# A change to a kernel

A Trainium2 kernel in raw Bass. Each change is traced through the code before it is run; then its result is given, and at the end why.

## The inputs

The reference program's inputs, by name, type and shape:

~~~text
L0_attn_x: float32 [4, 1024, 128]
L0_attn_wq: float32 [128, 32]
L0_attn_bq: float32 [32]
L0_attn_wqc: float32 [32, 0]
L0_attn_bqc: float32 [0]
L0_attn_wqr: float32 [128, 128]
L0_attn_bqr: float32 [128]
L0_attn_wkv: float32 [128, 32]
L0_attn_bkv: float32 [32]
L0_attn_wkr: float32 [128, 128]
L0_attn_bkr: float32 [128]
L0_attn_wkc: float32 [32, 0]
L0_attn_bkc: float32 [0]
L0_attn_wv: float32 [32, 128]
L0_attn_bv: float32 [128]
L0_attn_wo: float32 [128, 128]
L0_attn_bo: float32 [128]
L0_ffn_ln_scale: float32 [128]
L0_ffn_ln_bias: float32 [128]
L0_ffn_gate_w: float32 [8, 128]
L0_ffn_Wg: float32 [8, 128, 256]
L0_ffn_Wu: float32 [8, 128, 256]
L0_ffn_Wd: float32 [8, 256, 128]
L0_ffn_sWg: float32 [128, 256]
L0_ffn_sWu: float32 [128, 256]
L0_ffn_sWd: float32 [256, 128]
~~~

## The kernel

This version passes the check below. Parts that the changes do not touch are left out, as marked.

~~~python
from contextlib import ExitStack
import numpy as np
import concourse.bass as bass
from concourse import mybir
F32 = mybir.dt.float32
F32R = mybir.dt.float32r
BF16 = mybir.dt.bfloat16
I32 = mybir.dt.int32
ALU = mybir.AluOpType
ACT = mybir.ActivationFunctionType
AX_X = mybir.AxisListType.X
P = 128
B, S, E = 4, 1024, 128
H, HD = 16, 8
# ... lines 15 to 19 left out
CT = 512
NT = CT // P
CHUNKS = B * S // CT
PAIRS = CHUNKS // 2
GH = 4
NG = H // GH
G = B * NG
QT = S // P
VW = HD + 1
ROWS = 9 * HD
MROWS = ROWS + 3
KROWS = 96
PAIR_OF_ONES = float(np.array([0x3F803F80], np.uint32).view(np.float32)[0])
DMA = 16
# ... lines 34 to 47 left out
def wait(eng, sem, value):
    if value > 0:
        eng.wait_ge(sem, value)
STEPS = [
# ... lines 52 to 62 left out
NS = len(STEPS)
HALF0 = 3
PTN = 4
LAG = 2
# ... lines 67 to 98 stand in the diff
FULL_AT = (G - 2, 34)
EARLY_TILES = 24
# ... lines 101 to 106 left out
UNITS = [(q, 0, PAIR_T) for q in range(PAIRS)]
def chunks_of(u):
    q, lo, hi = UNITS[u]
# ... lines 110 to 127 left out
        for slot, items in enumerate(wide_items(g)):
# ... lines 129 to 135 left out
WIDE = wide_order()
def used_after(kind, g, which):
    return next(n + 1 for _, _, k, gg, w, n in WIDE if (k, gg, w) == (kind, g, which))
def block_kernel(nc, x_d, wq_d, wqs_d, bq_d, wk_d, wks_d, bk_d, wkv_d, bkv_d, wv_d, bv_d, wo_d, bo_d,
# ... lines 140 to 142 left out
    vd = nc.dram_tensor("v_ones", (B, P, QT, H * VW), F32, kind="Internal").ap()
# ... lines 144 to 150 left out
    with ExitStack() as top:
        ps = top.enter_context(nc.psum_tensor("ps", [P, 8, CT], F32))
        psw = ps[:, :, :].rearrange("p b n -> p (b n)")
        def sb(stack, name, shape, dt=F32):
            return stack.enter_context(nc.sbuf_tensor(name, shape, dt))
        def sem(stack, name):
            return stack.enter_context(nc.semaphore(name))
# ... lines 158 to 166 left out
        identb = sb(top, "identb", [P, P], BF16)
        neghalf = sb(top, "neghalf", [P, NT])
        RING = 3
# ... lines 170 to 175 stand in the diff
        mask = sb(top, "mask", [P, S])
        unread = x1[:].rearrange("p h t e -> p h (t e)").bitcast(BF16)
# ... lines 178 to 200 stand in the diff
        def fill_rows(sp, a, r, lo, hi, value):
            return sp.dma_start(a[lo:hi, r].rearrange("p h s -> p (h s)").bitcast(F32), const_d[value].partition_broadcast(hi - lo))
        def scores_for_max(pe, odd, g, which):
            hh, tiles = MAX_ITEMS[which]
            for qi, col in tiles:
                width = P * (qi + 1)
# ... lines 207 to 213 stand in the diff
            hh, tiles = MAX_ITEMS[which]
            wait(dve, wide_used, n - 1)
            for qi, col in tiles:
                width = P * (qi + 1)
                last = nc.vector.tensor_tensor_reduce(
                    out=unread[:, odd, col:col + width], in0=psw[:, 2 * CT * odd + col:2 * CT * odd + col + width],
# ... lines 220 to 225 stand in the diff
            last.then_inc(steps, 1)
            dve.wait_ge(steps, base + 1)
# ... lines 228 to 230 left out
            dve.wait_ge(steps, base + 2)
            nc.vector.tensor_scalar_add(ve, mv[:, :, 1], EPS).then_inc(steps, 1)
        with ExitStack() as one:
# ... lines 234 to 275 left out
            v_ready = sem(one, "v_ready")
            v_ok = sem(one, "v_ok")
            stored = [sem(one, f"stored{p}") for p in range(2)]
            NSTORE = 7
            GROUP0_AT = CHUNKS - 4
            FILL_AT = [1, 2, 3]
# ... lines 282 to 286 left out
            def _(sp):
# ... lines 288 to 292 left out
                def store(j, p):
                    c = 2 * j + p
                    at = slice(p * CT, (p + 1) * CT)
                    sp.wait_ge(v_ok, c + 1)
                    qb, kb, vb = qd[j], kd[j], vd[j]
                    sp.dma_start(vb[:, NT * p:NT * p + NT, :], v_st[:, p]).then_inc(stored[p], DMA)
                    sp.wait_ge(low_ok, 2 * c + 2)
                    for i in range(3):
# ... lines 301 to 319 stand in the diff
            def _(pool):
                nc.gpsimd.memset(neghalf[:], -0.5)
                nc.gpsimd.memset(identf[:], 0.0)
                nc.gpsimd.memset(identb[:], 0.0)
                nc.gpsimd.memset(v_st[:], 1.0).then_inc(ones_ok, 1)
                pool.wait_ge(ones_ok, 1)
                for m in (identf, identb):
                    last = nc.gpsimd.affine_select(out=m[:], in_=m[:], compare_op=ALU.not_equal, fill=1.0, base=0,
                                                   pattern=[[-1, P]], channel_multiplier=1)
                last.then_inc(ident_ok, 1)
                nc.gpsimd.memset(mask[:], 0.0).then_inc(mask_ok, 1)
                pool.wait_ge(mask_ok, 1)
                nc.gpsimd.affine_select(out=mask[:, S - P:], in_=mask[:, S - P:], compare_op=ALU.is_ge, fill=NEG, base=0,
                                        pattern=[[-1, P]], channel_multiplier=1).then_inc(mask_ok, 1)
# ... lines 334 to 359 left out
                for j in range(PAIRS):
                    pair(j)
# ... lines 362 to 367 stand in the diff
                                 (w_qs[:], wqs_d), (w_k[:], wk_d), (w_ks[:], wks_d), (cols[:, 2:4], bk_d),
                                 (w_v[0:DC, :], wv_d), (w_v[DC:DC + 1, :], bv_d)):
                    act.dma_start(dst, src).then_inc(w_in, DMA)
                def keep_xT(c, p):
                    act.wait_ge(xT_ready, c + 1)
                    wait(act, proj, 5 * (c - 1))
                    act.activation(xnT[:, p], ps[:, B_XT], ACT.Copy).then_inc(xT_ok, 1)
# ... lines 375 to 389 left out
                def part_mid(c, p, i):
                    act.wait_ge(rest_ok, 2 * c + i + 1)
                    act.activation(parts[:, p, i, 1], rest[:, p, i], ACT.Copy).then_inc(mid_ok, 1)
                def pair(j):
                    for p in range(2):
                        c = 2 * j + p
                        act.wait_ge(proj, 5 * c + 1)
                        wait(act, v_ready, c - 1)
# ... lines 398 to 404 left out
                        wait(act, stored[p], DMA * NSTORE * j)
                        for i in range(2):
# ... lines 407 to 411 left out
                            if i == 0:
                                act.wait_ge(v_ready, c + 1)
                                act.activation(v_st[:, p].rearrange("p t (h w) -> p (t h) w", w=VW)[:, :, 0:HD],
                                               ps[:, B_V].rearrange("p (th w) -> p th w", w=HD), ACT.Copy).then_inc(v_ok, 1)
                        if exists(c + 2, CHUNKS):
                            normalize_act(c + 2, p)
                for j in range(PAIRS):
# ... lines 419 to 424 stand in the diff
                    c = 2 * j + p
                    dve.wait_ge(x_ok[p], DMA * (j + 1))
                    ln_stats(dve, ln, 3 * c, x1[:, p], st1[:, p], mv1[:, p], ve1[:, p])
                def normalize(c, p):
                    dve.wait_ge(rstd_ok, c + 1)
                    nc.vector.scalar_tensor_tensor(nb1[:, p], mv1[:, p, :, 0], -1.0, rstd1[:, p], ALU.mult,
                                                   ALU.mult).then_inc(nb_ok, 1)
                    for t in range(BY_DVE):
                        last = nc.vector.tensor_scalar(x1[:, p, t], x1[:, p, t], mv1[:, p, t, 0:1], rstd1[:, p, t:t + 1],
                                                       ALU.subtract, ALU.mult)
# ... lines 435 to 442 left out
                def pair(j):
                    for p in range(2):
# ... lines 445 to 447 left out
                        for i in range(4):
                            dst, table = ((direct[:, p, i // 2], cos), (ps[:, 1 + i], sin))[i % 2]
                            dve.wait_ge(proj, 5 * c + 2 + i)
                            nc.vector.scalar_tensor_tensor(dst, ps[:, 1 + i], cols[:, i:i + 1],
                                                           table[:, at], ALU.add, ALU.mult).then_inc(rope, 1)
                            if i % 2:
                                dve.wait_ge(rope, 4 * c + i + 1)
                                nc.vector.tensor_tensor(direct[:, p, i // 2], direct[:, p, i // 2],
                                                        ps[:, 1 + i], ALU.add).then_inc(added, 1)
# ... lines 457 to 460 left out
                                    normalize(c + 2, p)
                for j in range(PAIRS):
# ... lines 463 to 471 stand in the diff
                    pe.wait_ge(xn_ok, c + 1)
                    pe.wait_ge(xn_act, c + 1)
# ... lines 474 to 481 left out
                def pair(j):
                    for p in range(2):
# ... lines 484 to 500 left out
                        last.then_inc(v_ready, 1)
                for j in range(PAIRS):
                    pair(j)
# ... lines 504 to 512 stand in the diff
        xfT = sb(top, "rows_turned", [P, 2, CT])
        xs = sb(top, "rows", [P, 2, 2, NT, XW])
# ... lines 515 to 606 left out
        def row_scale(pool, u):
            _, lo, hi = UNITS[u]
# ... lines 609 to 634 left out
        def keep_at(act, c, bank):
            act.wait_ge(at_turned, c + 1)
            wait(act, projected, c - 1)
            act.activation(x1T[:, c % 2], ps[:, bank], ACT.Copy).then_inc(at_kept, 1)
        def keep_proj(act, c, bank):
            act.wait_ge(projected, c + 1)
            act.activation(at_of(c).rearrange("p t e -> p (t e)"), ps[:, bank], ACT.Copy).then_inc(proj_kept, 1)
        def keep_xf(act, c, bank):
# ... lines 643 to 645 left out
            act.activation(xfT[:, c % 2], ps[:, bank], ACT.Copy).then_inc(xfT_ok, 1)
        def exps(act, u):
            _, lo, hi = UNITS[u]
            act.wait_ge(rt, RT * u + R1)
            act.activation(ex[:, lo:hi], lg[:, lo:hi], ACT.Exp).then_inc(ex_ok, 1)
        def prepare(dve, part):
# ... lines 652 to 662 left out
            elif part == 4:
                v.tensor_scalar(gate_s[:], gate[:], cols[:, 4:5], None, ALU.mult).then_inc(set_up, 1)
# ... lines 665 to 690 left out
        def shift(dve, k, c):
            dve.wait_ge(rstd_ok[k], c + 1)
            v.scalar_tensor_tensor(nb[:, k, c], mv[:, k, c, :, 0], -1.0, rstd[:, k, c], ALU.mult,
                                   ALU.mult).then_inc(shifted[k], 1)
# ... lines 695 to 702 left out
        def row_var_of(dve, u, part):
            _, lo, hi = UNITS[u]
            of = chunks_of(u)
            a = rr2[:, 0, lo:hi].rearrange("p (c t) -> p c t", t=NT)
            if part == 0:
                dve.wait_ge(rstd_ok[1], of.stop)
                wait(dve, row_root, u)
                v.tensor_tensor(a, rstd[:, 1, of], rstd[:, 1, of], ALU.mult).then_inc(row_var, 1)
            elif part == 1:
                dve.wait_ge(row_var, 3 * u + 1)
                v.tensor_tensor(a, a, mv[:, 1, of, :, 1], ALU.mult).then_inc(row_var, 1)
# ... lines 714 to 721 left out
        def scaled(dve, c, bank):
# ... lines 723 to 725 left out
            v.tensor_tensor(lg[:, i], ps[:, bank, c % 2 * NT * NE:(c % 2 + 1) * NT * NE].rearrange("p (t e) -> p t e", e=NE),
                            rr2[:, 1, i].unsqueeze(2).to_broadcast([P, NT, NE]), ALU.mult).then_inc(lg_ok, 1)
        def route1(dve, u, part):
            _, lo, hi = UNITS[u]
            n, l = RT * u, lg[:, lo:hi]
            if part == 0:
                dve.wait_ge(lg_ok, chunks_of(u).stop)
                v.tensor_tensor(l, l, base_lg[:].unsqueeze(1).to_broadcast([P, hi - lo, NE]), ALU.add).then_inc(rt, 1)
# ... lines 734 to 739 left out
        def route2(dve, u, part):
# ... lines 741 to 747 left out
            elif part == 1:
                dve.wait_ge(rt, n + 2)
                v.tensor_tensor(pr[:, i], ex[:, i], each(sc[:, 1, i]), ALU.mult).then_inc(rt, 1)
                dve.wait_ge(rt, n + 3)
                v.reduce_max(sc[:, 2, i], pr[:, i], AX_X).then_inc(rt, 1)
            elif part == 2:
# ... lines 754 to 756 left out
                v.tensor_tensor(tmp[:, i], tmp[:, i], rank[:, i], ALU.mult).then_inc(rt, 1)
# ... lines 758 to 762 left out
            elif part == 4:
                dve.wait_ge(rt, n + 8)
                v.scalar_tensor_tensor(pr[:, i], oh[:, 0, i], -2.0, pr[:, i], ALU.mult, ALU.add).then_inc(rt, 1)
                dve.wait_ge(rt, n + 9)
                v.reduce_max(sc[:, 4, i], pr[:, i], AX_X).then_inc(rt, 1)
            elif part == 5:
# ... lines 769 to 771 left out
                v.tensor_tensor(tmp[:, i], tmp[:, i], rank[:, i], ALU.mult).then_inc(rt, 1)
# ... lines 773 to 777 left out
            elif part == 7:
                dve.wait_ge(rt, n + 14)
                v.tensor_tensor(oh_b[:, q % 2, i], oh[:, 0, i], oh[:, 1, i], ALU.add).then_inc(rt, 1)
                dve.wait_ge(rt, n + 15)
                v.reduce_sum(sc[:, 6], oh_b[:, q % 2, i].rearrange("p t e -> p e t"), AX_X).then_inc(rt, 1)
            elif part == 8:
                dve.wait_ge(rt, n + 16)
                v.tensor_tensor(seen[:, u + 1], seen[:, u], sc[:, 6], ALU.add).then_inc(rt, 1)
                v.tensor_tensor(sc[:, 7, i], sc[:, 2, i], sc[:, 4, i], ALU.add).then_inc(rt, 1)
# ... lines 787 to 791 left out
            elif part == 10:
# ... lines 793 to 795 left out
                for k in range(2):
                    v.tensor_tensor(xs[:, lo // NT:hi // NT, k, :, COL_W],
                                    sc[:, 2 + 2 * k, i].rearrange("p (c t) -> p c t", t=NT),
                                    sc[:, 7, i].rearrange("p (c t) -> p c t", t=NT), ALU.mult).then_inc(rt, 1)
        R2_PARTS = 11
        def route3(dve, u, bank, at=0):
            _, lo, hi = UNITS[u]
            dve.wait_ge(ranked, u + 1)
            v.tensor_tensor(pr[:, lo:hi], ps[:, bank, at:at + (hi - lo) * NE].rearrange("p (t e) -> p t e", e=NE), region[:, lo:hi],
                            ALU.add).then_inc(rt, 1)
        def places(dve, u):
# ... lines 807 to 809 left out
            v.tensor_tensor(tmp[:, i], oh[:, 0, i], pr[:, i], ALU.mult).then_inc(rt, 1)
            v.tensor_tensor(ex[:, i], oh[:, 1, i], pr[:, i], ALU.mult).then_inc(rt, 1)
# ... lines 812 to 815 left out
        def turn_at(pe, c, bank):
            pe.wait_ge(wide_used, used_after("out", NG * (c // 2 + 1) - 1, c % 2))
# ... lines 818 to 844 left out
        def ranks(pe, u, bank, at=0):
# ... lines 846 to 855 left out
            nc.tensor.matmul(ps[:, bank, at:at + n].rearrange("p (t e) -> p t e", e=NE), ones_b[:],
                             seen[:, u].unsqueeze(1).to_broadcast([P, hi - lo, NE]),
# ... lines 858 to 876 stand in the diff
            TILE_RING = 9
            ring_words = 4 * CT
            q_words, k_words = (a[:].rearrange("p r h s -> p (r h s)").bitcast(F32) for a in (q_space, k_space))
            qw, kw = ([a[:, r * ring_words:(r + 1) * ring_words] for r in range(RING)] for a in (q_words, k_words))
# ... lines 881 to 1000 left out
            def hi(act, c):
# ... lines 1002 to 1008 left out
                act.activation(x_hi[:, c % 2], rows_of(c), ACT.Copy).then_inc(hi_ok, 1)
# ... lines 1010 to 1014 left out
            def get_y(eng, c, k):
                rows = slice(TOKENS * k + CT * c, TOKENS * k + CT * (c + 1))
                eng.dma_start(y_in(c)[:, k], y_d[rows].rearrange("(p t) e -> p t e", p=P)).then_inc(y_got[c], DMA)
# ... lines 1018 to 1020 left out
            def sync_behind(sp):
# ... lines 1022 to 1034 left out
                def tiles_to_row(of, a, n):
                    for dst, i in ((w_at, 0), (row_at, 1)):
                        sp.dma_start(dst[0:1, a:a + n], of[0:n, i:i + 1]).then_inc(tiles_in, DMA)
# ... lines 1038 to 1042 left out
                sp.wait_ge(pv_done, NS * G)
# ... lines 1044 to 1065 left out
                for p in range(2):
                    sp.wait_ge(sent[p], scattered(PAIRS))
# ... lines 1068 to 1092 left out
                for p in range(2):
                    sp.wait_ge(y_out[p], DMA * PAIRS)
# ... lines 1095 to 1125 left out
            def scalar_behind(act):
# ... lines 1127 to 1132 left out
                def keep_shared(c):
                    act.wait_ge(sh_down, c + 1)
                    act.activation(shared(c).rearrange("p t e -> p (t e)"), ps[:, B_DOWN],
                                   ACT.Copy).then_inc(sh_kept, 1)
# ... lines 1137 to 1216 left out
            def vector_behind(dve):
# ... lines 1218 to 1263 left out
                def total():
# ... lines 1265 to 1361 left out
                def destination(q):
# ... lines 1363 to 1366 left out
                    v.scalar_tensor_tensor(dump[:, r], xt[:, r, :, COL_ID], float(PICKS), tab[:, T_DUMP + 2 * q:T_DUMP + 2 * q + 2],
                                           ALU.is_ge, ALU.mult).then_inc(dump_ok, 1)
                    dve.wait_ge(dump_ok, q + 1)
                    v.tensor_tensor(to[:, r], dump[:, r], xt[:, r, :, COL_ID], ALU.add).then_inc(to_ok, 1)
                def tile_h(q):
# ... lines 1372 to 1374 left out
                    v.tensor_tensor(hu[:, q % 2].rearrange("p (i n) -> p i n", i=2),
                                    gs[:, q % 2].rearrange("p (i n) -> p i n", i=2), ps[:, b:b + 2, INTER:],
                                    ALU.mult).then_inc(h_ok, 1)
# ... lines 1378 to 1381 left out
                def out_row(c):
# ... lines 1383 to 1385 left out
                    v.tensor_tensor(yo[:, c % 2], yn[:, c % 2], x_mid(c), ALU.add).then_inc(yo_ok, 1)
# ... lines 1387 to 1443 left out
            def tensor_behind(pe, item):
# ... lines 1445 to 1483 left out
                pe.wait_ge(exp_ok, GH * NS * G)
# ... lines 1485 to 1487 left out
                pe.wait_ge(wide_used, ALL_WIDE)
                pe.wait_ge(proj_kept, A + 1)
                turn_at(pe, Z, B_ROWS[1])
                pe.wait_ge(oT_ok, 2 * G)
# ... lines 1492 to 1587 left out
                down(FRONT)
                gate_up(FRONT + 1, 1)
# ... lines 1590 to 1597 stand in the diff
            def bank_of(p):
                return 2 * (p % 2)
            @block.sync
            def _(sp):
# ... lines 1602 to 1620 stand in the diff
                def side(g, slot):
                    q, r = side_pair(g), g % NG
# ... lines 1623 to 1629 left out
                    if (g, slot) in XF_BACK:
                        c = XF_BACK.index((g, slot))
                        begun(g, slot)
                        if c == 0:
                            sp.wait_ge(pv_done, NS * (G - 2))
# ... lines 1635 to 1641 left out
                    for i in range(2):
# ... lines 1643 to 1648 left out
                        if (r, slot) == (2, 26 + 4 * i):
                            copy_rows(sp, c)
# ... lines 1651 to 1684 stand in the diff
                        root(pool, 0, 2 * q)
                        root(pool, 0, 2 * q + 1)
# ... lines 1687 to 1693 left out
                    if q >= 1 and r in (0, 1) and 1 <= s < NS - 1 or g == G - 1 and s >= 2:
                        pool.wait_ge(exp_ok, GH * NS * g + GH * (s + 1))
                    if q >= 0 and r == 3 and g < G - 1 and s >= NS - 2:
                        scatter(pool, q, s - (NS - 2))
                    if q >= 1 and r == 0 and 1 <= s < NS - 1:
# ... lines 1699 to 1701 left out
                    if g == G - 1 and s >= 2:
                        for i in ([0], [1], [2, 3], [4, 5], [6, 7], [8], [9], [10])[s - 2]:
# ... lines 1704 to 1722 stand in the diff
            def _(act):
                def keep_out(g, half):
                    act.wait_ge(pv_done, NS * g + (HALF0, NS)[half])
                    if g > 0:
                        act.wait_ge(wide_used, used_after("out", g - 1, half))
                    act.activation(oT[:, half], ps[:, B_O + half], ACT.Copy).then_inc(oT_ok, 1)
# ... lines 1729 to 1751 left out
                for g in range(G):
                    for s in range(NS):
                        width = sum(n for _, _, n, _ in STEPS[s][1])
                        wait(act, pv_done, NS * g + s - PTN + 1)
                        for hh in range(GH):
                            n = GH * NS * g + GH * s + hh
                            act.wait_ge(score_ready, n + 1)
                            act.activation(expT[:, (NS * g + s) % PTN, hh, 0:width], ps[:, B_S + hh % 2, 0:width],
                                           ACT.Exp, scale=SCALE).then_inc(exp_ok, 1)
                            side(g, GH * s + hh)
                        if s == LAG and g > 0:
                            keep_out(g - 1, 1)
                        if s == HALF0 + LAG:
                            keep_out(g, 0)
                keep_out(G - 1, 1)
# ... lines 1767 to 1773 stand in the diff
                        scaled(dve, 2 * g, bank_of(p))
                    elif kind == "logits1":
                        scaled(dve, 2 * g + 1, bank_of(p))
                    elif kind == "ranks":
                        route3(dve, g, bank_of(p))
                    elif kind == "base":
                        keep_base(dve, bank_of(p))
                    elif kind == "full":
                        dve.wait_ge(full_ok, 1)
                        v.tensor_copy(counts[:, 0], ps[:, bank_of(p), 0:NE]).then_inc(full_ok, 1)
                    elif kind == "max":
                        dve.wait_ge(wide_ready, n + 1)
                        if which == 0:
# ... lines 1787 to 1797 stand in the diff
                        v.reciprocal(rsum[:, which], o[:, :, HD]).then_inc(recip_ok, 1)
                        dve.wait_ge(recip_ok, 2 * g + which + 1)
                        wait(dve, mid_ok, 2 * (g // NG) - 2)
                        to_rows = at_all[:, g // NG % 2, which, :, g % NG * GH * HD:(g % NG + 1) * GH * HD]
                        v.tensor_tensor(to_rows.rearrange("p t (h d) -> p t h d", d=HD),
                                        o[:, :, 0:HD].rearrange("p (t h) d -> p t h d", h=GH),
                                        rsum[:, which].rearrange("p (t h) -> p t h", h=GH).unsqueeze(3).to_broadcast([P, NT, GH, HD]),
                                        ALU.mult).then_inc(wide_used, 1)
# ... lines 1806 to 1870 left out
                def early_table(part):
                    k = kcol[:]
                    if part == 0:
# ... lines 1874 to 1876 left out
                        v.tensor_scalar(full_n[:], counts[:, 0], 1.0 / P, 1.0 / (2 * P) - 0.5, ALU.mult, ALU.add).then_inc(table1, 1)
                        dve.wait_ge(table1, 2)
                        v.tensor_scalar_add(full_n[:], full_n[:], ROUND).then_inc(table1, 1)
                    elif part == 1:
# ... lines 1881 to 1883 left out
                        v.tensor_tensor(tri1[:], upto_of, full_n[:].unsqueeze(1).to_broadcast([P, NE, NE]),
                                        ALU.mult).then_inc(table1, 1)
# ... lines 1886 to 1890 left out
                    elif part == 3:
                        dve.wait_ge(table1, 7)
                        v.reduce_sum(at1[:, 0:1], le1[:, 0], AX_X).then_inc(table1, 1)
                        v.tensor_tensor(le1[:, 1], le1[:, 0], full_n[:], ALU.mult).then_inc(table1, 1)
                    elif part == 4:
                        dve.wait_ge(table1, 8)
                        v.tensor_scalar(tiles1[:, 0:1], at1[:, 0:1], float(NE - 1), 2.0 * INTER, ALU.min, ALU.mult).then_inc(table1, 1)
                        dve.wait_ge(table1, 9)
                        v.reduce_sum(at1[:, 1:2], le1[:, 1], AX_X).then_inc(table1, 1)
                        v.scalar_tensor_tensor(at1[:, 2:3], at1[:, 0:1], float(REGION // P), k, ALU.mult, ALU.add).then_inc(table1, 1)
                    elif part == 5:
# ... lines 1902 to 1904 left out
                        v.tensor_scalar(tiles1[:, 1:2], at1[:, 3:4], float(P), None, ALU.mult).then_inc(table1, 1)
# ... lines 1906 to 1913 left out
                def halve(dve, e):
                    if e == 0:
                        dve.wait_ge(late_in, DMA * LATE)
# ... lines 1917 to 1925 stand in the diff
                        side(g, slot)
                        for p, _, at, *rest in items:
                            if at == slot:
                                item(p, *rest)
# ... lines 1930 to 1932 left out
                item(len(WIDE) - 1, *WIDE[-1][2:])
                vector_behind(dve)
            @block.tensor
            def _(pe):
                def reuse(p):
                    _, _, kind, g, _, n = WIDE[p - 2]
                    if n is not None:
                        pe.wait_ge(wide_used, n + 1)
# ... lines 1941 to 1956 left out
                def item(p, kind, g, which, n):
                    odd = p % 2
                    reuse(p)
                    if kind in ("turn0", "turn1"):
                        turn_at(pe, 2 * g + int(kind[-1]), bank_of(p))
                    elif kind in ("project0", "project1"):
                        project(pe, 2 * g + int(kind[-1]), bank_of(p))
                    elif kind in ("xf0", "xf1"):
                        turn_xf(pe, 2 * g + int(kind[-1]), bank_of(p))
                    elif kind == "logits0":
                        logits(pe, 2 * g, bank_of(p))
                    elif kind == "logits1":
                        logits(pe, 2 * g + 1, bank_of(p))
                    elif kind == "ranks":
                        ranks(pe, g, bank_of(p))
                    elif kind == "full":
                        pe.wait_ge(rt, RT * (EARLY_PAIRS - 1) + R1 + 17)
                        nc.tensor.matmul(ps[:, bank_of(p), 0:NE], ones_b[:], seen[:, EARLY_PAIRS], start=True,
                                         stop=True).then_inc(full_ok, 1)
                    elif kind == "base":
                        pe.wait_ge(set_up, 8)
                        nc.tensor.matmul(ps[:, bank_of(p), 0:NE], lnb_all[:], gate[:], start=True,
                                         stop=True).then_inc(base_ok, 1)
                    elif kind == "max":
                        if which == 0:
# ... lines 1982 to 1991 stand in the diff
                            last = nc.tensor.transpose(ps[:, 2 * odd, t * P:(t + 1) * P], oT[:, which, t::NT],
                                                       identf[:])
                        last.then_inc(wide_ready, 1)
                def product(g, s, part):
                    half, segs = STEPS[s]
                    first, end = s in (0, HALF0), s in (HALF0 - 1, NS - 1)
                    if part == 0:
                        pe.wait_ge(exp_ok, GH * NS * g + GH * (s + 1))
                        if DIAGS[s]:
                            pe.wait_ge(masked, NDIAG * g + DIAG_UNTIL[s])
                        if first:
                            wait(pe, oT_ok, 2 * (g - 1) + half + 1)
                    pieces = [(kt, q0 + o, min(CT // 2, n - o), col + o) for kt, q0, n, col in segs
                              for o in range(0, n, CT // 2)]
                    cut = (len(pieces) + 1) // 2
                    for i, (kt, q0, n, col) in list(enumerate(pieces))[slice(0, cut) if part == 0 else slice(cut, None)]:
                        at = q0 - CT * half
                        for hh in range(GH):
                            last = nc.tensor.matmul(
                                ps[32 * hh:32 * hh + VW, B_O + half, at:at + n], vr[:, g % RING, kt, hh * VW:(hh + 1) * VW],
                                expT[:, (NS * g + s) % PTN, hh, col:col + n], start=first and i == 0,
                                stop=end and i == len(pieces) - 1)
                    if part == (len(pieces) > 1):
                        last.then_inc(pv_done, 1)
                def product_behind(g, s, part):
                    if s >= LAG:
# ... lines 2018 to 2039 stand in the diff
                                    item(p, *rest)
                            if hh % 2:
                                product_behind(g, s, hh // 2)
                for s in range(NS - LAG, NS):
                    for part in range(2):
                        product(G - 1, s, part)
                tensor_behind(pe, item)
# ... lines 2047 to 2082 left out
~~~

## The check

Each version is built for the chip and then run in the instruction-level simulator with its race detector on. The run must end, and the outputs must be finite and agree with the reference within bounds. A version can fail by a data race, a semaphore race, a deadlock, NaN or inf, wrong values, a read of memory that it has not written, or a refusal by the build. The simulator fills memory that was never written with NaN and refuses most reads of bytes that still belong to an earlier tile.

## Change 1, to the kernel above

~~~diff
--- before.py
+++ after.py
@@ -67,32 +67,40 @@
 DIAGS = [[col for kt, q0, n, col in segs if q0 == kt * P] for _, segs in STEPS]
 DIAG_UNTIL = [sum(len(d) for d in DIAGS[:s + 1]) for s in range(NS)]
 NDIAG = DIAG_UNTIL[-1]
-HEAD_ITEMS = [[(7, 0)], [(3, 0), (0, CT)], [(6, 0)], [(2, 0), (1, CT)], [(5, 0)], [(4, 0)]]
-MAX_ITEMS = [(hh, tiles) for hh in range(GH) for tiles in HEAD_ITEMS]
+FIRST_ITEMS = [[(3, 0), (0, CT)], [(2, 0), (1, CT)]]
+SECOND_ITEMS = [[(7, 0)], [(6, 0)], [(5, 0)], [(4, 0)]]
+MAX_ITEMS = [(hh, tiles) for part in (FIRST_ITEMS, SECOND_ITEMS) for hh in range(GH) for tiles in part]
 NM = len(MAX_ITEMS)
-EARLY = 8
-IN_ONE = 18
+NM0 = GH * len(FIRST_ITEMS)
+OWN_FROM = NM0 + 8
 def wide_items(g):
+    def maxima_of(off, a, b):
+        return [("max", off, i) for i in range(a, b)]
     if g == -1:
-        seq = [("max", 1, i) for i in range(NM)]
-        return [seq[:IN_ONE + 1] + [("neg", 1, 0)] + seq[IN_ONE + 1:] + [("neg", 1, 1)]]
-    nxt = [("max", 1, i) for i in range(0 if g == 0 else EARLY, NM)] if g + 1 < G else []
-    neg = [("neg", 1, 0), ("neg", 1, 1)] if g + 1 < G else []
-    early = [("max", 2, i) for i in range(EARLY)] if g + 2 < G else []
-    prev = [("out", -1, 1)] if g > 0 else []
+        return [maxima_of(1, 0, NM0 + 2) + [("neg", 1, 0)] + maxima_of(1, NM0 + 2, OWN_FROM)]
+    more = g + 1 < G
+    slots = [[] for _ in range(GH * NS)]
     if g == 0:
-        seq = nxt[:17] + neg[:1] + nxt[17:22] + [("out", 0, 0)] + nxt[22:] + early[:4] + neg[1:] + early[4:]
+        for i, item in enumerate(maxima_of(0, OWN_FROM, NM)):
+            slots[i // 2].append(item)
+        begin, lead = (NM - OWN_FROM) // 2, 2
     else:
-        seq = nxt[:11] + prev + neg[:1] + nxt[11:] + early[:1] + [("out", 0, 0)] + early[1:4] + neg[1:] + early[4:]
-    slots, at = [[] for _ in range(GH * NS)], 0
-    for i, item in enumerate(seq):
-        at = max(at, i * (GH * NS - 1) // max(N_ITEMS, len(seq)))
+        begin, lead = 0, 4
+    seq = maxima_of(1, 0, lead if more else 0) + [("neg", 0, 1)] + maxima_of(1, lead, NM0 + 4 if more else lead)
+    seq += [("out", -1, 1)] if g > 0 else []
+    seq += (maxima_of(1, NM0 + 4, NM0 + 6) + [("neg", 1, 0)] + maxima_of(1, NM0 + 6, NM0 + 10)) if more else []
+    seq += [("out", 0, 0)] + (maxima_of(1, NM0 + 10, NM) if more else [])
+    costs = [{"max": 6 if which < NM0 else 8, "neg": 2, "out": 8}[kind] for kind, _, which in seq]
+    total, at, sofar = max(sum(costs), 200), begin, 0
+    for item, cost in zip(seq, costs):
+        at = max(at, begin + sofar * (GH * NS - 1 - begin) // total)
         if item[0] == "out":
             at = max(at, GH * (LAG + 2 + (0 if item[2] else HALF0 - 1)))
+        if item[:2] == ("neg", 0):
+            at = max(at, begin + 5 if begin == 0 else begin + 2)
         slots[at].append(item)
+        sofar += cost
     return slots
-N_FIRST = NM + 2
-N_ITEMS = NM + 2 + 2
 SIDE = {"turn0": (0, 17), "turn1": (0, 20), "project0": (0, 24), "project1": (0, 27),
         "xf0": (2, 22), "xf1": (2, 25), "logits0": (2, 28), "logits1": (2, 31), "ranks": (3, 27)}
 BASE_AT = (NG - 1, 30)
@@ -170,6 +178,7 @@
         x1 = sb(top, "x_in", [P, 2, NT, E])
         q_space = sb(top, "q_space", [P, RING, GH, S], BF16)
         qr = q_space[0:KROWS]
+        qv = qr.rearrange("p r h s -> p r (h s)").rearrange("p r (f h t) -> p r f h t", f=2, h=GH)
         k_space = sb(top, "k_space", [P, RING, GH, S], BF16)
         kr = k_space[0:KROWS]
         vr = sb(top, "vr", [P, RING, QT, GH * VW])
@@ -178,23 +187,33 @@
         mx = sb(top, "mx", [P, 2, GH * QT])
         wide_ready = sem(top, "wide_ready")
         wide_used = sem(top, "wide_used")
-        IN_DMAS = 10
+        left = sb(top, "left", [P, 2, GH * QT // 2])
+        negs = sb(top, "negs", [P, 2, 2, 3, GH, QT // 2], BF16)
+        negT = sb(top, "negT", [3 * GH * QT // 2, 2, P], BF16)
+        zeroed = sem(top, "zeroed")
+        split = sem(top, "split")
+        neg_in = [[sem(top, f"neg_in{r}_{f}") for f in range(2)] for r in range(RING)]
+        B_S, B_O = 4, 6
+        IN_DMAS = 13
         group_in = [sem(top, f"group_in{r}") for r in range(RING)]
         rows_in = sem(top, "rows_in")
         mask_ok = sem(top, "mask_ok")
         late_in = sem(top, "late_in")
         ident_ok = sem(top, "ident_ok")
         LATE = 10
-        def load_group(sp, g, pieces=range(4)):
+        def load_group(sp, g, pieces=range(5)):
             b, hg, r = g // NG, g % NG, g % RING
             qg, kg = (a[b, hg * GH:(hg + 1) * GH].rearrange("h s d t -> (s d) h t") for a in (qd, kd))
             for i in pieces:
                 if i == 3:
-                    sp.dma_start(vr[:, r], vd[b][:, :, hg * GH * VW:(hg + 1) * GH * VW]).then_inc(group_in[r], DMA)
                     fill_rows(sp, qr, r, ROWS, MROWS, 0).then_inc(group_in[r], DMA)
                     continue
+                if i == 4:
+                    sp.dma_start(vr[:, r], vd[b][:, :, hg * GH * VW:(hg + 1) * GH * VW]).then_inc(group_in[r], DMA)
+                    continue
                 row, end = 3 * HD * i, 3 * HD * (i + 1)
-                sp.dma_start(qr[row:end, r], qg).then_inc(group_in[r], DMA)
+                for f in range(2):
+                    sp.dma_start(qv[row:end, r, f], qg[:, :, CT * f:CT * (f + 1)]).then_inc(group_in[r], DMA)
                 sp.dma_start(kr[row:end - i * HD, r], kg[i * HD:]).then_inc(group_in[r], DMA)
                 if i:
                     sp.dma_start(kr[end - i * HD:end, r], kg[0:i * HD]).then_inc(group_in[r], DMA)
@@ -207,7 +226,7 @@
                 for lo in range(0, width, CT):
                     hi = min(width, lo + CT)
                     at = 2 * CT * odd + col
-                    last = nc.tensor.matmul(psw[:, at + lo:at + hi], qr[:, g % RING, hh, qi * P:(qi + 1) * P],
+                    last = nc.tensor.matmul(psw[:, at + lo:at + hi], qv[:, g % RING, qi // NT, hh, P * (qi % NT):P * (qi % NT + 1)],
                                             kr[:, g % RING, hh, lo:hi], start=True, stop=True)
             last.then_inc(wide_ready, 1)
         def maxima(dve, n, odd, g, which):
@@ -220,6 +239,34 @@
                     in1=mask[:, S - width:], scale=1.0, scalar=NEG, op0=ALU.add, op1=ALU.max,
                     accum_out=mx[:, g % 2, QT * hh + qi:QT * hh + qi + 1])
             last.then_inc(wide_used, 1)
+        def split_neg(pool, g, f):
+            pool.wait_ge(wide_used, used_after("max", g, (NM0, NM)[f] - 1))
+            base = 10 * g + 5 * f
+            n = [negs[:, g % 2, f, s] for s in range(3)]
+            m = mx[:, g % 2].rearrange("p (h q) -> p h q", q=QT)[:, :, QT // 2 * f:QT // 2 * (f + 1)]
+            l = left[:, f].rearrange("p (h q) -> p h q", q=QT // 2)
+            nc.gpsimd.tensor_scalar(n[0], m, -1.0, None, ALU.mult).then_inc(split, 1)
+            pool.wait_ge(split, base + 1)
+            nc.gpsimd.tensor_tensor(l, m, n[0], ALU.add).then_inc(split, 1)
+            pool.wait_ge(split, base + 2)
+            nc.gpsimd.tensor_scalar(n[1], l, -1.0, None, ALU.mult).then_inc(split, 1)
+            pool.wait_ge(split, base + 3)
+            nc.gpsimd.tensor_tensor(l, l, n[1], ALU.add).then_inc(split, 1)
+            pool.wait_ge(split, base + 4)
+            nc.gpsimd.tensor_scalar(n[2], l, -1.0, None, ALU.mult).then_inc(split, 1)
+        def turn_neg(pe, odd, g, f):
+            pe.wait_ge(split, 10 * g + 5 * (f + 1))
+            nc.tensor.transpose(psw[0:3 * GH * QT // 2, 2 * CT * odd:2 * CT * odd + P // 2].bitcast(BF16),
+                                negs[:, g % 2, f].rearrange("p s h q -> p (s h q)"), identb[:]).then_inc(wide_ready, 1)
+        def keep_neg(dve, n, odd, g, f):
+            dve.wait_ge(wide_ready, n + 1)
+            if g > 0:
+                dve.wait_ge(neg_in[(g - 1) % RING][f], DMA * ((g - 1) // RING + 1))
+            nc.vector.tensor_copy(negT[:, f, :], psw[0:3 * GH * QT // 2, 2 * CT * odd:2 * CT * odd + P // 2]
+                                  .bitcast(BF16)).then_inc(wide_used, 1)
+        def place_neg(eng, g, f):
+            eng.wait_ge(wide_used, used_after("neg", g, f))
+            eng.dma_start(qv[ROWS:MROWS, g % RING, f].rearrange("p h t -> p (h t)"), negT[:, f, :]).then_inc(neg_in[g % RING][f], DMA)
         def ln_stats(dve, steps, base, src, st, mv, ve):
             for t in range(NT):
                 last = nc.vector.bn_stats(st[:, t, :], src[:, t, :])
@@ -301,19 +348,21 @@
                         for which, dst in enumerate((qb, kb)):
                             sp.dma_start(dst[:, i, :, at], parts[:, p, which, i]).then_inc(stored[p], DMA)
                 for c in range(1, CHUNKS):
+                    if c == GROUP0_AT:
+                        sp.wait_ge(rows_in, DMA * 2 * RING)
+                        for i in range(2):
+                            sp.wait_ge(stored[i], DMA * NSTORE)
+                    if 0 <= c - GROUP0_AT < 3:
+                        load_group(sp, 0, ([4, 0], [1], [2])[c - GROUP0_AT])
                     store((c - 1) // 2, (c - 1) % 2)
+                    if c == 1:
+                        load_group(sp, 0, [3])
                     if c in FILL_AT:
                         r = FILL_AT.index(c)
                         fill_rows(sp, kr, r, ROWS, KROWS, 1).then_inc(rows_in, DMA)
                         fill_rows(sp, qr, r, MROWS, KROWS, 0).then_inc(rows_in, DMA)
-                    if c == GROUP0_AT:
-                        sp.wait_ge(rows_in, DMA * 2 * RING)
-                        for i in range(2):
-                            sp.wait_ge(stored[i], DMA * NSTORE)
-                    if c >= GROUP0_AT:
-                        load_group(sp, 0, [c - GROUP0_AT])
+                store(PAIRS - 1, 1)
                 load_group(sp, 1)
-                store(PAIRS - 1, 1)
                 for p in range(2):
                     sp.wait_ge(stored[p], DMA * NSTORE * PAIRS)
             @block.gpsimd
@@ -362,6 +411,7 @@
                 part_rest(CHUNKS - 1, 1, 1)
                 for i in range(2):
                     part_low(CHUNKS - 1, 1, i)
+                split_neg(pool, 0, 0)
             @block.scalar
             def _(act):
                 for dst, src in ((w_kv[:], wkv_d), (w_q[:], wq_d), (b_kv[:], bkv_d), (cols[:, 0:2], bq_d),
@@ -419,6 +469,11 @@
                     pair(j)
                 for i in range(2):
                     part_mid(CHUNKS - 1, 1, i)
+                act.wait_ge(mask_ok, 2)
+                act.wait_ge(v_ready, CHUNKS)
+                for i in range(2):
+                    act.activation(ps[:, B_O + i], mask[:, 0:CT], ACT.Copy).then_inc(zeroed, 1)
+                place_neg(act, 0, 0)
             @block.vector
             def _(dve):
                 def stats(j, p):
@@ -463,9 +518,12 @@
                     pair(j)
                 dve.wait_ge(mask_ok, 2)
                 dve.wait_ge(xT_ready, CHUNKS)
-                for k in range(IN_ONE):
-                    dve.wait_ge(wide_ready, k + 1)
-                    maxima(dve, k, k % 2, 0, k)
+                for g, _, kind, of, which, n in WIDE:
+                    if g == -1 and kind == "max":
+                        dve.wait_ge(wide_ready, n + 1)
+                        maxima(dve, n, n % 2, of, which)
+                    elif g == -1:
+                        keep_neg(dve, n, n % 2, of, which)
             @block.tensor
             def _(pe):
                 def turn(c, p):
@@ -504,9 +562,13 @@
                 pe.wait_ge(added, 2 * CHUNKS)
                 pe.wait_ge(xT_ok, CHUNKS)
                 pe.wait_ge(group_in[0], DMA * IN_DMAS)
-                for k in range(IN_ONE):
-                    wait(pe, wide_used, k - 1)
-                    scores_for_max(pe, k % 2, 0, k)
+                for g, _, kind, of, which, n in WIDE:
+                    if g == -1:
+                        wait(pe, wide_used, n - 1)
+                        if kind == "max":
+                            scores_for_max(pe, n % 2, of, which)
+                        else:
+                            turn_neg(pe, n % 2, of, which)
         at_all = sb(top, "attn_rows", [P, 2, 2, NT, E])
         x_rows = sb(top, "x_rows", [P, 2, NT, E])
         x1T = sb(top, "attn_turned", [P, 2, CT])
@@ -858,19 +920,13 @@
                              start=False, stop=True).then_inc(ranked, 1)
         with ExitStack() as two:
             expT = sb(two, "expT", [P, PTN, GH, CT])
-            left = sb(two, "left", [P, 2, 2 * QT])
-            negs = sb(two, "negs", [P, 2, 2, 2, 3, QT], BF16)
-            negT = sb(two, "negT", [2 * 3 * QT, 2, P], BF16)
             oT = sb(two, "oT", [P, 2, CT])
             rsum = sb(two, "rsum", [P, 2, NT * GH])
             w_hi_ok = sem(two, "w_hi_ok")
             w_lo_ok = sem(two, "w_lo_ok")
-            zeroed = sem(two, "zeroed")
-            neg_in = [[sem(two, f"neg_in{r}_{f}") for f in range(2)] for r in range(RING)]
             score_ready = sem(two, "score_ready")
             exp_ok = sem(two, "exp_ok")
             masked = sem(two, "masked")
-            split = sem(two, "split")
             pv_done = sem(two, "pv_done")
             oT_ok = sem(two, "oT_ok")
             recip_ok = sem(two, "recip_ok")
@@ -1590,8 +1646,6 @@
                 down(FRONT + 1)
                 for c in range(FRONT + 1, CHUNKS):
                     sum_rows(c)
-            B_S, B_O = 4, 6
-            NEG_DMAS = 2
             block = two.enter_context(nc.Block())
             def of_group(g):
                 return [(p, *e) for p, e in enumerate(WIDE) if e[0] == g]
@@ -1602,19 +1656,13 @@
                 def load(g):
                     wait(sp, pv_done, NS * (g - RING + 1))
                     load_group(sp, g)
-                def place_neg(g, f):
-                    for h in range(2):
-                        sp.dma_start(qr[ROWS:MROWS, g % RING, 2 * f + h, :],
-                                     negT[3 * QT * h:3 * QT * (h + 1), f, :]).then_inc(neg_in[g % RING][f], DMA)
-                for f in range(2):
-                    sp.wait_ge(wide_used, used_after("neg", 0, f))
-                    place_neg(0, f)
                 for dst, src in ((wo[:], wo_d), (bo_all[:], bo_d.partition_broadcast(P)), (gate[:], gate_d),
                                  (cols[:, 4:5], lns_d), (cols[:, 5:6], lnb_d), (tab[:], tab_d.partition_broadcast(P)),
                                  (w_gu[:, 0:NE, 0:INTER], wg_d.rearrange("e h i -> h e i")),
                                  (w_gu[:, 0:NE, INTER:], wu_d.rearrange("e h i -> h e i")),
                                  (w_gu[:, NE, 0:INTER], swg_d), (w_gu[:, NE, INTER:], swu_d)):
                     sp.dma_start(dst, src).then_inc(late_in, DMA)
+                LOAD_AT = GH * LAG
                 XF_BACK = [(G - 2, 10), (G - 2, 14), (G - 2, 18), (G - 2, 22), (G - 1, 1), (G - 1, 5)]
                 def begun(g, slot):
                     wait(sp, exp_ok, GH * NS * g + slot)
@@ -1651,34 +1699,17 @@
                         if (r, slot) == (2, 32 + 4 * i):
                             store_xf(sp, c)
                 for g in range(G):
-                    if g + 2 < G:
-                        load(g + 2)
                     items = of_group(g)
                     for slot in range(GH * NS):
+                        if slot == LOAD_AT and g + 2 < G:
+                            load(g + 2)
                         side(g, slot)
                         for p, _, at, kind, gg, which, n in items:
                             if at == slot and kind == "neg":
-                                sp.wait_ge(wide_used, n + 1)
-                                place_neg(gg, which)
+                                place_neg(sp, gg, which)
                 sync_behind(sp)
             @block.gpsimd
             def _(pool):
-                def split_neg(g, f):
-                    pool.wait_ge(wide_used, used_after("max", g, NM // 2 * (f + 1) - 1))
-                    base = 10 * g + 5 * f
-                    m = mx[:, g % 2, 2 * QT * f:2 * QT * (f + 1)]
-                    n = [negs[:, g % 2, f, :, s, :] for s in range(3)]
-                    lf = left[:, f]
-                    m3, l3 = (a.rearrange("p (h q) -> p h q", q=QT) for a in (m, lf))
-                    nc.gpsimd.tensor_scalar(n[0], m3, -1.0, None, ALU.mult).then_inc(split, 1)
-                    pool.wait_ge(split, base + 1)
-                    nc.gpsimd.tensor_tensor(l3, m3, n[0], ALU.add).then_inc(split, 1)
-                    pool.wait_ge(split, base + 2)
-                    nc.gpsimd.tensor_scalar(n[1], l3, -1.0, None, ALU.mult).then_inc(split, 1)
-                    pool.wait_ge(split, base + 3)
-                    nc.gpsimd.tensor_tensor(l3, l3, n[1], ALU.add).then_inc(split, 1)
-                    pool.wait_ge(split, base + 4)
-                    nc.gpsimd.tensor_scalar(n[2], l3, -1.0, None, ALU.mult).then_inc(split, 1)
                 def side(g, s):
                     q, r = side_pair(g), g % NG
                     if q >= 0 and r == 0 and s == 9:
@@ -1704,19 +1735,19 @@
                             scatter(pool, q, i)
                     if g == G - 1 and s == 7:
                         root(pool, 0, A)
-                for f in range(2):
-                    split_neg(0, f)
                 constants(pool)
                 for g in range(G):
                     for s in range(NS):
+                        if s == int(g == 0):
+                            split_neg(pool, g, 1)
                         if DIAGS[s]:
                             pool.wait_ge(exp_ok, GH * NS * g + GH * (s + 1))
                         for col in DIAGS[s]:
                             tile = expT[:, (NS * g + s) % PTN, :, col:col + P]
                             nc.gpsimd.affine_select(out=tile, in_=tile, compare_op=ALU.is_ge, fill=0.0, base=0,
                                                     pattern=[[0, GH], [1, P]], channel_multiplier=-1).then_inc(masked, 1)
-                        if s in (HALF0, HALF0 + 3) and g + 1 < G:
-                            split_neg(g + 1, int(s > HALF0))
+                        if s == HALF0 + 1 and g + 1 < G:
+                            split_neg(pool, g + 1, 0)
                         side(g, s)
                 gpsimd_behind(pool)
             @block.scalar
@@ -1767,7 +1798,6 @@
                 scalar_behind(act)
             @block.vector
             def _(dve):
-                v.memset(ps[:, B_O:B_O + 2, :], 0.0).then_inc(zeroed, 1)
                 def item(p, kind, g, which, n):
                     odd = p % 2
                     if kind == "logits0":
@@ -1787,11 +1817,7 @@
                             wait(dve, split, 10 * (g - 1))
                         maxima(dve, n, odd, g, which)
                     elif kind == "neg":
-                        dve.wait_ge(wide_ready, n + 1)
-                        if g > 0:
-                            dve.wait_ge(neg_in[(g - 1) % RING][which], NEG_DMAS * DMA * ((g - 1) // RING + 1))
-                        v.tensor_copy(negT[:, which, :], psw[0:6 * QT, 2 * CT * odd:2 * CT * odd + P // 2]
-                                      .bitcast(BF16)).then_inc(wide_used, 1)
+                        keep_neg(dve, n, odd, g, which)
                     elif kind == "out":
                         dve.wait_ge(wide_ready, n + 1)
                         o = ps[:, 2 * odd].rearrange("p (n w) -> p n w", w=32)
@@ -1917,9 +1943,6 @@
                     v.tensor_copy(w_hi[:, e], w_gu[:, e]).then_inc(w_hi_ok, 1)
                     dve.wait_ge(w_hi_ok, e + 1)
                     v.tensor_tensor(w_lo[:, e], w_gu[:, e], w_hi[:, e], ALU.subtract).then_inc(w_lo_ok, 1)
-                for p, e in enumerate(WIDE):
-                    if e[0] == -1 and e[5] >= IN_ONE:
-                        item(p, *e[2:])
                 for g in range(G):
                     items = of_group(g)
                     for slot in range(GH * NS):
@@ -1982,10 +2005,7 @@
                             pe.wait_ge(group_in[g % RING], DMA * IN_DMAS * (g // RING + 1))
                         scores_for_max(pe, odd, g, which)
                     elif kind == "neg":
-                        pe.wait_ge(split, 10 * g + 5 * (which + 1))
-                        nc.tensor.transpose(
-                            psw[0:6 * QT, 2 * CT * odd:2 * CT * odd + P // 2].bitcast(BF16),
-                            negs[:, g % 2, which].rearrange("p h s q -> p (h s q)"), identb[:]).then_inc(wide_ready, 1)
+                        turn_neg(pe, odd, g, which)
                     else:
                         pe.wait_ge(oT_ok, 2 * g + which + 1)
                         for t in range(NT):
@@ -2018,22 +2038,19 @@
                         product(g, s - LAG, part)
                     elif g > 0:
                         product(g - 1, s - LAG + NS, part)
-                for p, e in enumerate(WIDE):
-                    if e[0] == -1 and e[5] >= IN_ONE:
-                        item(p, *e[2:])
-                pe.wait_ge(zeroed, 1)
+                pe.wait_ge(zeroed, 2)
                 for g in range(G):
                     items = of_group(g)
                     for s in range(NS):
                         for hh in range(GH):
                             n = GH * NS * g + GH * s + hh
-                            if s == 0 and hh % 2 == 0:
-                                pe.wait_ge(neg_in[g % RING][hh // 2], NEG_DMAS * DMA * (g // RING + 1))
+                            if s in (0, HALF0) and hh == 0:
+                                pe.wait_ge(neg_in[g % RING][s // HALF0], DMA * (g // RING + 1))
                             wait(pe, exp_ok, n - 1)
                             for kt, q0, m, col in STEPS[s][1]:
                                 last = nc.tensor.matmul(ps[:, B_S + hh % 2, col:col + m],
                                                         kr[:, g % RING, hh, kt * P:(kt + 1) * P],
-                                                        qr[:, g % RING, hh, q0:q0 + m], start=True, stop=True)
+                                                        qv[:, g % RING, STEPS[s][0], hh, q0 - CT * STEPS[s][0]:q0 - CT * STEPS[s][0] + m], start=True, stop=True)
                             last.then_inc(score_ready, 1)
                             for p, _, at, *rest in items:
                                 if at == GH * s + hh:
~~~

### Trace

1. The diff in order.
 - Item tables: FIRST_ITEMS (q tiles 0–3), SECOND_ITEMS (tiles 4–7), NM0=8, NM=24, OWN_FROM=16; `wide_items` rewritten.
 - `qv`: a view of `qr` with f outermost.
 - `left`, `negs`, `negT`, `zeroed`, `split`, `neg_in` and `B_S`/`B_O` move to the top level; IN_DMAS becomes 13.
 - `load_group` has five pieces; max scores read `qv`.
 - New `split_neg`, `turn_neg`, `keep_neg`, `place_neg`.
 - Block one: sync order, pool split, ACT zeroing of banks 6 and 7 plus a placement, vector and PE loops over WIDE.
 - Block two: late loads come first, `load` moves to slot 8, pool splits move, the memset goes, PE waits at s=0 and s=3 and reads `qv`.

2. DMA count. Pieces 0, 1, 2 issue two q loads each (6) and k loads 1+2+2 (5); piece 3 issues one fill; piece 4 issues one v load. That is 13, matching IN_DMAS. The old count was 3+5+2=10. Group 0 receives [3] at c=1, [4,0] at c=4, [1] at c=5 and [2] at c=6, so all 13 arrive. CHUNKS is 8 and GROUP0_AT is 4.

3. Can group 0 read `qd[0]` before it is stored? At c=4, chunks 0, 1 and 2 have been issued. `stored[0] >= 112` could in principle be filled by chunk 2, but chunk 2's stores wait `v_ok`, and ACT gives that only after `wait(act, stored[p], DMA * NSTORE * j)`, i.e. 112. The wait therefore means chunk 0; `stored[1]` has only chunk 1. Closed.

4. Layout. `qv` is [96, 3, 2, 4, 512]. Tile qi=5 reads f=1, columns 128–255. Score steps 0–2 belong to half 0 and later ones to half 1; `product` already uses `q0 - CT * half` within a 512-wide bank, so the new slice stays in range. `negs[:, g % 2, f]` flattens to (s h q), 48 columns; the transpose gives [48,128]. The destination [3, 2048] runs s, h, q·128+t, the same element order. Both sides hold 6144 elements, and the old pair [3,1024] against [24,128] also relied on element order.

5. Does a placement overwrite rows still being used for maxima? Placing (g,0) writes only the f=0 half of rows 72–74. The f=0 maxima are items 0–7, and the neg item follows them in `wide_used`. Items 8–23 read only f=1. Zeros from piece 3 land before PE passes the 13-DMA wait. Closed.

6. First trip, block one. WIDE at g=-1 has 17 items: max 0–9, neg at n=10, max 10–15. Pool's `split_neg(pool, 0, 0)` waits `wide_used >= 8`, by which time all four heads' columns 0–3 of `mx` are written. It raises `split` to 5. PE at n=10 waits 5 and DVE copies; ACT waits `wide_used >= 11` and issues the DMA. Before that, pool finishes its last `part_low` and ACT its last `part_mid`, so no cycle appears. `identb` precedes `split` on pool, with `ident_ok` on its select.

7. `mx` columns: pool reads h·8+0..3 while DVE writes h·8+4..7. The bytes are disjoint. Reuse by group g+2 is held by `wait(dve, split, 10 * (g - 1))`: for group 2 that means 10, both splits of group 0. The split order is (0,0),(0,1),(1,0),(1,1), agreeing with `base = 10 * g + 5 * f`. Closed.

8. Zeroing. ACT copies `mask[:, 0:CT]` to banks 6 and 7. The select changes only columns 896–1023, so the source is zero after `mask_ok` 2. Could PE or DVE still be in those banks? `v_ready` at 8 is raised by PE's last projection work, and the Trainium skill's TensorE page says matmuls complete in program order. PE's later wide items and DVE's `maxima` and `keep_neg` use banks 0–3, and DVE's projection lines that print use banks 1–4. ACT reads B_V itself, earlier in its own queue, and the last `part_mid`'s wait on `rest_ok` 16 covers that read, since Pool raises it only after `gelu_ok` 32. The bank constants for B_V and B_XT are left out. The Trainium skill's PSUM page permits ScalarE fp32 writes. PE waits `zeroed >= 2` in block two, before its group loop.

9. Group 0 slots, NS=10 by the eight-entry scatter tuple for s≥2, so 40 slots. Own maxima 16–23 fill slots 0–3. Then begin=4, total=200: max 0 and 1 at slots 4 and 5 or earlier, neg (0,1) computed as 4+12·35//200=6, raised to 9. Pool reaches split (0,1) at s=1, after the s=0 mask that needs exp_ok 4. PE waits `neg_in[0][1]` at slot 12, after the item at 9. The sync queue's load at slot 8 waits for pv_done 0, so placement is not blocked. No deadlock.

10. Middle group. Max 0–3, then neg (g,1) at 24·39//200=4; out (g-1,1) at max(15,16)=16; neg (g+1,0) at 106·39//200=20; last max at 188·39//200=36. Pool splits (g+1,0) at s=4, whose masks need at most exp_ok for 20 slots, all issued before PE's item at slot 20. Max 7 stands at slot 8. `turn1` at slot 20 needs out (g-1,1), slot 16. Closed.

11. `load(g+2)` at slot 8 waits pv_done NS·g; PE issues group g-1's last products at s=0 and 1, slots 0–7. neg (g,1) at slot 4 is placed before it. The ring slot overwritten was group g-1's, whose reads are complete. Group g+2's first maximum comes at slot 0 of g+1 under its `group_in` wait.

12. Last group: `more` is false, so neg (G-1,1) at slot 2, out (G-2,1) at 16, out (G-1,0) later. split (G-1,1) at pool s=0 waits max 23 from group G-2. No index exceeds 39.

13. Removed waits. The sync queue no longer waits for negs of group 0 before the late loads. Their destinations are weight and table buffers, while that wait covered the placements: `negT` and the rows of `qr` that they overwrite. `negT` reuse is held by `neg_in[(g-1) % RING][f]` at 16·((g-1)//RING+1), one DMA per placement. `negs` parity reuse follows `wide_used` past the older neg item.

14. Space: the moved tiles add 128+384+512=1024 bytes to block one, and block two's sum is unchanged. Removed names (N_FIRST, IN_ONE, NEG_DMAS) have no printed remaining use.

15. No fault is forced by the printed lines. The riskiest new access is the placement of f=0 negatives while f=1 maxima read the same rows' other half; `qv` with f outermost, and `used_after("neg", g, f)`, close it. ACT's write to banks 6 and 7 is second, closed against PE by `v_ready` and against ACT's own read by `rest_ok` 16. The forecast is a pass.

Verdict before the run: it passes the check (chance of passing: 80 in 100).

### Result

The version passed the check. It also gave the right result on a Trainium2 chip.

## Why change 1 passed

A near version deadlocked:

~~~text
DeadlockException: Deadlock detected!
simulate(): machine quiescent with 53 timeline(s) still parked — deadlock:
  core 0 I-1066: parked on SemWait { wait: SyncWait { sync_type: semaphore, id: 101, ant_name: Some("wide_used"), wait_mode: sem_ge_imm, wait_value: Some(28), wait_reg: None }, receive_overhead_ns: 0 }
  core 0 I-2125: parked on SemWait { wait: SyncWait { sync_type: semaphore, id: 187, ant_name: Some("exp_ok"), wait_mode: sem_ge_imm, wait_value: Some(8), wait_reg: None }, receive_overhead_ns: 35 }
[cut]
~~~

From that version to this one (the hunks that bear on the fault; 4 others are left out):

~~~diff
--- before.py
+++ after.py
@@ -1739,7 +1738,7 @@
                 constants(pool)
                 for g in range(G):
-                    if g > 0:
-                        split_neg(pool, g, 1)
                     for s in range(NS):
+                        if s == int(g == 0):
+                            split_neg(pool, g, 1)
                         if DIAGS[s]:
                             pool.wait_ge(exp_ok, GH * NS * g + GH * (s + 1))
@@ -1748,6 +1747,4 @@
                             nc.gpsimd.affine_select(out=tile, in_=tile, compare_op=ALU.is_ge, fill=0.0, base=0,
                                                     pattern=[[0, GH], [1, P]], channel_multiplier=-1).then_inc(masked, 1)
-                        if g == 0 and s == 1:
-                            split_neg(pool, 0, 1)
                         if s == HALF0 + 1 and g + 1 < G:
                             split_neg(pool, g + 1, 0)
~~~

The tightest place is the f=1 split of group 0. In `wide_items(0)`, begin is 4, so ("neg", 0, 1) computes to 4+12·35//200=6, and `begin + 2` gives the same slot 6. PE therefore issues score n=6, then `turn_neg` waits `split` 10, and score n=7 stands behind it on PE.

Here Pool runs `if s == int(g == 0): split_neg(pool, g, 1)` at s=1 ahead of the mask wait. Its latest `exp_ok` wait is then at most 4, which needs only slots 0 to 3. Own maxima 16–23 sit in those slots too, and the split needs `wide_used` 25.

The near version put `if g == 0 and s == 1: split_neg(pool, 0, 1)` after `pool.wait_ge(exp_ok, ...)`, which is 8 at s=1. The eighth exponential needs score n=7, PE holds that behind `split` 10, and Pool would raise `split` only after `exp_ok` 8. That closes the cycle.

The message shows I-2125 parked on `exp_ok` 8, likely Pool. I-1066 waits `wide_used` 28: the neg item has n=27, so this is likely the sync queue's `place_neg`, a victim. PE's wait is not in the printed part. The rule comes from the code: each engine's queue waits in order.

The trace in hindsight. The forecast was right. Step 9 decided it: Pool reaches the split "after the s=0 mask that needs exp_ok 4".

Step 9 is false in "raised to 9": `begin + 5` applies only when begin is 0, so the slot is 6, and "after the item at 9" falls with it. At 9 the near version's order would have looked harmless, so the trace missed how tight this is.

Step 10's "24·39//200=4" leaves out the floor, so the slot is 5; step 11's "at slot 4" is likewise 5. Step 12's "at slot 2" is 5.

Step 8 rested on left-out bank constants; the simulator pass settles that doubt only for the simulator, and the correct chip result agrees.

To carry over. When a producer's work moves within one engine's queue, compare the waits ahead of it with the exact slot at which the consumer's queue blocks on it, and evaluate any conditional slot floor before trusting that slot.
